# Four weight staging slots, layer outputs overlaid on the staging buffer, index scratch moved into the embedding buffer and index conversion split in two

A Trainium2 kernel in raw Bass, reviewed for correctness before it was run.

## The reference

~~~python
import numpy as np
import jax
import jax.numpy as jnp
def _softmax(x, axis=-1):
    return jax.nn.softmax(x, axis=axis)
def _gelu(x):
    return jax.nn.gelu(x, approximate=True)
def _silu(x):
    return jax.nn.silu(x)
def _sigmoid(x):
    return jax.nn.sigmoid(x)
def _layernorm(x, axis=-1, eps=1e-05):
    m = jnp.mean(x, axis=axis, keepdims=True)
    v = jnp.var(x, axis=axis, keepdims=True)
    return (x - m) / jnp.sqrt(v + eps)
def _scatter_add(tgt, idx, src, axis=0):
    return tgt.at[idx].add(src)
def _segment_sum(src, seg, n):
    return jax.ops.segment_sum(src, seg, n)
kernel_name = 'mk_rec_standalone_d1_rec_r8_72999e'
def setup_inputs(seed: int=0):
    np.random.seed(seed)
    _w = jnp.asarray
    def _rec_inputs():
        import jax
        import jax.numpy as jnp
        _rk = jax.random.key(seed)
        r_ids = jnp.stack([jax.random.randint(jax.random.fold_in(jax.random.fold_in(_rk, 1), 0), (2048,), 449, 999945, jnp.int32), jax.random.randint(jax.random.fold_in(jax.random.fold_in(_rk, 1), 1), (2048,), 18, 999839, jnp.int32), jax.random.randint(jax.random.fold_in(jax.random.fold_in(_rk, 1), 2), (2048,), 611, 999903, jnp.int32), jax.random.randint(jax.random.fold_in(jax.random.fold_in(_rk, 1), 3), (2048,), 200, 999716, jnp.int32), jax.random.randint(jax.random.fold_in(jax.random.fold_in(_rk, 1), 4), (2048,), 1, 999701, jnp.int32), jax.random.randint(jax.random.fold_in(jax.random.fold_in(_rk, 1), 5), (2048,), 64, 999919, jnp.int32), jax.random.randint(jax.random.fold_in(jax.random.fold_in(_rk, 1), 6), (2048,), 28, 999409, jnp.int32), jax.random.randint(jax.random.fold_in(jax.random.fold_in(_rk, 1), 7), (2048,), 49, 999881, jnp.int32), jax.random.randint(jax.random.fold_in(jax.random.fold_in(_rk, 1), 8), (2048,), 81, 999921, jnp.int32), jax.random.randint(jax.random.fold_in(jax.random.fold_in(_rk, 1), 9), (2048,), 341, 999959, jnp.int32), jax.random.randint(jax.random.fold_in(jax.random.fold_in(_rk, 1), 10), (2048,), 145, 999885, jnp.int32), jax.random.randint(jax.random.fold_in(jax.random.fold_in(_rk, 1), 11), (2048,), 1564, 999830, jnp.int32), jax.random.randint(jax.random.fold_in(jax.random.fold_in(_rk, 1), 12), (2048,), 427, 999549, jnp.int32), jax.random.randint(jax.random.fold_in(jax.random.fold_in(_rk, 1), 13), (2048,), 331, 999050, jnp.int32), jax.random.randint(jax.random.fold_in(jax.random.fold_in(_rk, 1), 14), (2048,), 3, 999906, jnp.int32), jax.random.randint(jax.random.fold_in(jax.random.fold_in(_rk, 1), 15), (2048,), 62, 999689, jnp.int32), jax.random.randint(jax.random.fold_in(jax.random.fold_in(_rk, 1), 16), (2048,), 30, 999653, jnp.int32), jax.random.randint(jax.random.fold_in(jax.random.fold_in(_rk, 1), 17), (2048,), 574, 999883, jnp.int32), jax.random.randint(jax.random.fold_in(jax.random.fold_in(_rk, 1), 18), (2048,), 275, 999449, jnp.int32), jax.random.randint(jax.random.fold_in(jax.random.fold_in(_rk, 1), 19), (2048,), 6, 999437, jnp.int32), jax.random.randint(jax.random.fold_in(jax.random.fold_in(_rk, 1), 20), (2048,), 171, 999767, jnp.int32), jax.random.randint(jax.random.fold_in(jax.random.fold_in(_rk, 1), 21), (2048,), 782, 999991, jnp.int32), jax.random.randint(jax.random.fold_in(jax.random.fold_in(_rk, 1), 22), (2048,), 11, 999726, jnp.int32), jax.random.randint(jax.random.fold_in(jax.random.fold_in(_rk, 1), 23), (2048,), 276, 999500, jnp.int32), jax.random.randint(jax.random.fold_in(jax.random.fold_in(_rk, 1), 24), (2048,), 29, 999909, jnp.int32), jax.random.randint(jax.random.fold_in(jax.random.fold_in(_rk, 1), 25), (2048,), 42, 124982, jnp.int32)], axis=1)
        return r_ids
    r_ids = _rec_inputs()
    def _L0_rec_setup():
        import jax, jax.numpy as jnp
        import numpy as np
        B, F, E, H = (512, 26, 64, 125000)
        D = F * E
        key = jax.random.key(seed)
        ks = jax.random.split(key, 12)
        s = 0.02
        return {'ids': jax.random.randint(ks[0], (B, F), 0, H), 'emb': jax.random.normal(ks[1], (H, E), jnp.float32) * s, 'cross_w': jax.random.normal(ks[2], (3, D), jnp.float32) * s, 'cross_b': jnp.zeros((3, D), jnp.float32), 'w1': jax.random.normal(ks[3], (D, 1024), jnp.float32) * s, 'b1': jnp.zeros((1024,), jnp.float32), 'w2': jax.random.normal(ks[4], (1024, 512), jnp.float32) * s, 'b2': jnp.zeros((512,), jnp.float32), 'w3': jax.random.normal(ks[5], (512, 256), jnp.float32) * s, 'b3': jnp.zeros((256,), jnp.float32), 'out_w': jax.random.normal(ks[6], (D + 256, 1), jnp.float32) * s, 'out_b': jnp.zeros((), jnp.float32)}
    _L0_rec_all = _L0_rec_setup()
    _L0_rec_in = {k: v for k, v in _L0_rec_all.items() if k in ('emb', 'cross_w', 'cross_b', 'w1', 'b1', 'w2', 'b2', 'w3', 'b3', 'out_w', 'out_b')}
    del _L0_rec_all
    return {'r_ids': r_ids, 'L0_rec_emb': _L0_rec_in['emb'], 'L0_rec_cross_w': _L0_rec_in['cross_w'], 'L0_rec_cross_b': _L0_rec_in['cross_b'], 'L0_rec_w1': _L0_rec_in['w1'], 'L0_rec_b1': _L0_rec_in['b1'], 'L0_rec_w2': _L0_rec_in['w2'], 'L0_rec_b2': _L0_rec_in['b2'], 'L0_rec_w3': _L0_rec_in['w3'], 'L0_rec_b3': _L0_rec_in['b3'], 'L0_rec_out_w': _L0_rec_in['out_w'], 'L0_rec_out_b': _L0_rec_in['out_b']}
def reference(r_ids, L0_rec_emb, L0_rec_cross_w, L0_rec_cross_b, L0_rec_w1, L0_rec_b1, L0_rec_w2, L0_rec_b2, L0_rec_w3, L0_rec_b3, L0_rec_out_w, L0_rec_out_b):
    import jax
    import jax.numpy as jnp
    def _L0_rec_ref(ids, emb, cross_w, cross_b, w1, b1, w2, b2, w3, b3, out_w, out_b):
        import jax, jax.numpy as jnp
        import numpy as np
        B, F, E, H = (512, 26, 64, 125000)
        D = F * E
        x0 = emb[ids].reshape(ids.shape[0], -1)
        x = x0
        for i in range(cross_w.shape[0]):
            s = x @ cross_w[i]
            x = x0 * s[:, None] + cross_b[i] + x
        h = jax.nn.relu(x0 @ w1 + b1)
        h = jax.nn.relu(h @ w2 + b2)
        h = jax.nn.relu(h @ w3 + b3)
        logit = jnp.concatenate([x, h], axis=1) @ out_w + out_b
        return jax.nn.sigmoid(logit)
    y = _L0_rec_ref(r_ids, L0_rec_emb, L0_rec_cross_w, L0_rec_cross_b, L0_rec_w1, L0_rec_b1, L0_rec_w2, L0_rec_b2, L0_rec_w3, L0_rec_b3, L0_rec_out_w, L0_rec_out_b)
    return y
_drawn_inputs = setup_inputs
def setup_inputs(seed=0):
    import zlib
    import numpy as np
    out = dict(_drawn_inputs(seed))
    spreads = {'L0_rec_cross_b': (0.0, 0.8),
     'L0_rec_b1': (0.0, 0.8),
     'L0_rec_b2': (0.0, 0.8),
     'L0_rec_b3': (0.0, 0.494)}
    factors = {'L0_rec_emb': 8.0,
     'L0_rec_cross_w': 8.0,
     'L0_rec_w1': 8.0,
     'L0_rec_w2': 8.0,
     'L0_rec_w3': 8.0}
    for name, (base, spread) in spreads.items():
        noise = np.random.default_rng([zlib.crc32(name.encode()), seed]).standard_normal(out[name].shape)
        drawn = base * np.exp(spread * noise) if base else spread * noise
        out[name] = jnp.asarray(drawn.astype(out[name].dtype))
    for name, factor in factors.items():
        out[name] = (out[name] * factor).astype(out[name].dtype)
    return out
~~~

## The kernel before

This version passed the check below.

~~~python
import concourse.bass as bass
from concourse import mybir
from contextlib import ExitStack
def dcn_ranker_kernel(nc, r_ids, emb, cross_w, cross_b, w1, b1, w2, b2, w3, b3, out_w, out_b, out):
    F32 = mybir.dt.float32
    F32R = mybir.dt.float32r
    I32 = mybir.dt.int32
    ALU = mybir.AluOpType
    ACT = mybir.ActivationFunctionType
    P = 128
    B, F = r_ids.shape
    H, E = emb.shape
    D = F * E
    N1, N2, N3 = w1.shape[1], w2.shape[1], w3.shape[1]
    CROSS = cross_w.shape[0]
    TILES = B // P
    K1, K2, K3 = D // P, N1 // P, N2 // P
    VECS = CROSS + 1
    W1C = N1 + VECS
    FPK = P // E
    GK = 4
    GROUPS = [list(range(k, min(k + GK, K1))) for k in range(0, K1, GK)]
    NG = len(GROUPS)
    NF = [len(g) * FPK for g in GROUPS]
    F0 = [g[0] * FPK for g in GROUPS]
    cut = -(-W1C // 3)
    cut += cut % 2
    PIECES = [(0, cut), (cut, W1C - (W1C - cut) // 2), (W1C - (W1C - cut) // 2, W1C)]
    assert all((b - a) % 2 == 0 and 256 <= b - a <= 512 for a, b in PIECES)
    HB = N1 // P // 2
    assert N1 % P == 0 and N2 == 4 * P and N3 <= 512 and NG % 2 == 0 and HB * P <= 512
    STAGE = N1
    W2K, W3K = STAGE // N2, STAGE // N3
    LOADS = [("w1", k, 1) for k in range(K1)]
    LOADS += [("w2", k, W2K) for k in range(0, K2, W2K)]
    LOADS += [("w3", k, W3K) for k in range(0, K3, W3K)]
    SLOTS = 2
    W1_SPLIT, W2_SPLIT, W3_SPLIT = K1, K1 + K2 // W2K, len(LOADS)
    ctx = ExitStack()
    with ctx:
        def sb(name, shape, dt=F32):
            return ctx.enter_context(nc.sbuf_tensor(name, shape, dt))
        def pb(name):
            return ctx.enter_context(nc.psum_tensor(name, [P, 512], F32))
        def sem(name):
            return ctx.enter_context(nc.semaphore(name))
        w1_hi, w1_lo = sb("w1_hi", [P, K1, W1C], F32R), sb("w1_lo", [P, K1, W1C], F32R)
        w2_hi, w2_lo = sb("w2_hi", [P, K2, N2], F32R), sb("w2_lo", [P, K2, N2], F32R)
        w3_hi, w3_lo = sb("w3_hi", [P, K3, N3], F32R), sb("w3_lo", [P, K3, N3], F32R)
        stage = sb("stage", [P, SLOTS, STAGE])
        b1_rows, b2_rows, b3_rows = sb("b1_rows", [P, N1]), sb("b2_rows", [P, N2]), sb("b3_rows", [P, N3])
        out_w_rows = sb("out_w_rows", [P, N3])
        out_b_rows = sb("out_b_rows", [P, 1])
        x_raw = sb("x_raw", [P, D])
        xT_hi, xT_lo = sb("xT_hi", [P, K1, P], F32R), sb("xT_lo", [P, K1, P], F32R)
        h1 = sb("h1", [P, N1])
        h1T_hi, h1T_lo = sb("h1T_hi", [P, K2, P], F32R), sb("h1T_lo", [P, K2, P], F32R)
        h2 = sb("h2", [P, N2])
        h2T_hi, h2T_lo = sb("h2T_hi", [P, K3, P], F32R), sb("h2T_lo", [P, K3, P], F32R)
        h3 = sb("h3", [P, N3])
        ids = sb("ids", [P, TILES * F], I32)
        idx = sb("idx", [P, TILES * F], I32)
        tile_idx = sb("tile_idx", [P, F], I32)
        clamped, wrap = h1[:, 0:TILES * F], h1[:, 512:512 + TILES * F]
        VR = (2 * CROSS + 1) * K1
        vec_rows = sb("vec_rows", [VR, P])
        vec_cols = sb("vec_cols", [P, VR])
        identity = sb("identity", [P, P])
        ones = sb("ones", [P, P])
        bias_sums = sb("bias_sums", [P, CROSS, K1])
        products = sb("products", [P, K1])
        partials = sb("partials", [P, CROSS])
        consts = sb("consts", [P, CROSS])
        dots = sb("dots", [P, TILES, VECS])
        h3_dots = sb("h3_dots", [P, TILES])
        scale = sb("scale", [P, TILES])
        term = sb("term", [P, TILES])
        logits = sb("logits", [P, TILES])
        result = sb("result", [P, TILES])
        table = sb("table", [P, 1])
        l1_bank = [pb(f"l1_bank{i}") for i in range(3)]
        l23_bank = pb("l23_bank")
        x_bank = [pb(f"x_bank{i}") for i in range(2)]
        h_bank = [pb(f"h_bank{i}") for i in range(2)]
        ids_loaded = sem("ids_loaded")
        vecs_loaded = sem("vecs_loaded")
        rows_loaded = sem("rows_loaded")
        stage_loaded = [sem(f"stage_loaded{i}") for i in range(SLOTS)]
        hi_split = sem("hi_split")
        weights_split = sem("weights_split")
        identity_set = sem("identity_set")
        ones_set = sem("ones_set")
        vecs_transposed = sem("vecs_transposed")
        vec_cols_ready = sem("vec_cols_ready")
        cross_hi_ready = sem("cross_hi_ready")
        cross_ready = sem("cross_ready")
        partials_ready = sem("partials_ready")
        consts_summed = sem("consts_summed")
        gathered = [sem(f"gathered{g}") for g in range(NG)]
        gather_begun = sem("gather_begun")
        idx_ready = sem("idx_ready")
        x_transposed = sem("x_transposed")
        xT_hi_ready = sem("xT_hi_ready")
        xT_ready = sem("xT_ready")
        l1_done = sem("l1_done")
        h1_ready = sem("h1_ready")
        h1_transposed = sem("h1_transposed")
        h1T_hi_ready = sem("h1T_hi_ready")
        h1T_ready = sem("h1T_ready")
        l2_done = sem("l2_done")
        h2_ready = sem("h2_ready")
        h2_transposed = sem("h2_transposed")
        h2T_hi_ready = sem("h2T_hi_ready")
        h2T_ready = sem("h2T_ready")
        l3_done = sem("l3_done")
        h3_ready = sem("h3_ready")
        h3_read = sem("h3_read")
        chained = sem("chained")
        logits_ready = sem("logits_ready")
        result_ready = sem("result_ready")
        stored = sem("stored")
        block = ctx.enter_context(nc.Block())
        @block.sync
        def _(sync):
            sync.dma_start(ids[:, :], r_ids.rearrange("(p t) f -> p (t f)", p=P)).then_inc(ids_loaded, 16)
            for n, (name, k, m) in enumerate(LOADS):
                if n >= SLOTS:
                    sync.wait_ge(weights_split, n - SLOTS + 1)
                src = {"w1": w1, "w2": w2, "w3": w3}[name][k * P:(k + m) * P, :]
                dst = stage[:, n % SLOTS, :]
                if m > 1:
                    src = src.rearrange("(m p) c -> p m c", m=m)
                    dst = dst.rearrange("p (m c) -> p m c", m=m)
                sync.dma_start(dst, src).then_inc(stage_loaded[n % SLOTS], 16)
            sync.wait_ge(result_ready, 1)
            sync.dma_start(out[:, 0].rearrange("(p t) -> p t", p=P), result[:, :]).then_inc(stored, 16)
            sync.wait_ge(stored, 16)
        @block.gpsimd
        def _(pool):
            pool.memset(identity[:, :], 0.0).then_inc(identity_set, 1)
            pool.wait_ge(identity_set, 1)
            pool.affine_select(out=identity[:, :], in_=identity[:, :], compare_op=ALU.not_equal, fill=1.0,
                               base=0, pattern=[[-1, P]], channel_multiplier=1).then_inc(identity_set, 1)
            pool.memset(ones[:, :], 1.0).then_inc(ones_set, 1)
            with pool.Fori(0, TILES) as t:
                for g in range(NG):
                    pool.wait_ge(idx_ready, NG * t + g + 1)
                    pool.sem_inc(gather_begun, 1)
                    for f in range(F0[g], F0[g] + NF[g]):
                        pool.indirect_dma_start(
                            out=x_raw[:, f * E:(f + 1) * E], out_offset=None, in_=emb,
                            in_offset=bass.IndirectOffsetOnAxis(ap=tile_idx[:, f:f + 1], axis=0),
                        ).then_inc(gathered[g], 16)
        @block.scalar
        def _(act):
            act.dma_start(vec_rows[0:CROSS * K1, :], cross_w.rearrange("v (k p) -> (v k) p", p=P)).then_inc(vecs_loaded, 16)
            act.dma_start(vec_rows[CROSS * K1:VECS * K1, :],
                          out_w[0:D, 0].rearrange("(k p) -> k p", p=P)).then_inc(vecs_loaded, 16)
            act.dma_start(vec_rows[VECS * K1:VR, :], cross_b.rearrange("v (k p) -> (v k) p", p=P)).then_inc(vecs_loaded, 16)
            for rows, src in ((b1_rows, b1), (b2_rows, b2), (b3_rows, b3), (out_b_rows, out_b)):
                act.dma_start(rows[:, :], src.rearrange("(o n) -> o n", o=1).broadcast_to([P, src.shape[0]])).then_inc(rows_loaded, 16)
            act.dma_start(out_w_rows[:, :],
                          out_w[D:D + N3, 0].rearrange("(o n) -> o n", o=1).broadcast_to([P, N3])).then_inc(rows_loaded, 16)
            act.wait_ge(ones_set, 1)
            act.activation(table[:, :], ones[:, 0:1], ACT.Sigmoid)
            def split_hi(n):
                name, k, m = LOADS[n]
                act.wait_ge(stage_loaded[n % SLOTS], 16 * (n // SLOTS + 1))
                dst = {"w1": w1_hi, "w2": w2_hi, "w3": w3_hi}[name][:, k:k + m, 0:STAGE // m]
                src = stage[:, n % SLOTS, :].rearrange("p (m c) -> p m c", m=m)
                act.activation(dst, src, ACT.Copy).then_inc(hi_split, 1)
            def x_hi(t, g):
                act.wait_ge(x_transposed, NG * t + g + 1)
                ks, n = GROUPS[g], len(GROUPS[g])
                act.activation(xT_hi[:, ks[0]:ks[0] + n, :].rearrange("p k b -> p (k b)"),
                               x_bank[g % 2][:, 0:n * P], ACT.Copy).then_inc(xT_hi_ready, 1)
            def h1_hi(t):
                for half in range(2):
                    act.wait_ge(h1_transposed, 2 * t + half + 1)
                    act.activation(h1T_hi[:, half * HB:(half + 1) * HB, :].rearrange("p k b -> p (k b)"),
                                   h_bank[half][:, 0:HB * P], ACT.Relu).then_inc(h1T_hi_ready, 1)
            def h2_hi(t):
                act.wait_ge(h2_transposed, t + 1)
                act.activation(h2T_hi[:, :, :].rearrange("p k b -> p (k b)"), h_bank[0][:, 0:K3 * P],
                               ACT.Relu).then_inc(h2T_hi_ready, 1)
            def step(t, first=False, second=False, last=False):
                for g in range(NG):
                    if first:
                        for k in GROUPS[g]:
                            split_hi(k)
                        if g == 0:
                            x_hi(0, 0)
                    if g < NG - 1:
                        x_hi(t, g + 1)
                    elif first:
                        for n in range(W1_SPLIT, len(LOADS)):
                            split_hi(n)
                        x_hi(t + 1, 0)
                    elif not last:
                        x_hi(t + 1, 0)
                    if g == 0 and not first and not second:
                        h2_hi(t - 2)
                h1_hi(t)
            act.wait_ge(vecs_transposed, 1)
            act.activation(vec_cols[:, :], h_bank[0][:, 0:VR], ACT.Copy).then_inc(vec_cols_ready, 1)
            act.wait_ge(vec_cols_ready, 1)
            act.activation(w1_hi[:, :, N1:W1C], vec_cols[:, 0:VECS * K1].rearrange("p (v k) -> p k v", v=VECS),
                           ACT.Copy).then_inc(cross_hi_ready, 1)
            step(0, first=True)
            step(1, second=True)
            with act.Fori(2, TILES - 1) as t:
                step(t)
            step(TILES - 1, last=True)
            h2_hi(TILES - 2)
            h2_hi(TILES - 1)
            act.wait_ge(logits_ready, 1)
            act.activation(result[:, :], logits[:, :], ACT.Sigmoid).then_inc(result_ready, 1)
        @block.vector
        def _(dve):
            links = [0]
            def link(instruction):
                links[0] += 1
                instruction.then_inc(chained, 1)
                dve.wait_ge(chained, links[0])
            def split_lo(n):
                name, k, m = LOADS[n]
                dve.wait_ge(hi_split, n + 1)
                hi, lo = {"w1": (w1_hi, w1_lo), "w2": (w2_hi, w2_lo), "w3": (w3_hi, w3_lo)}[name]
                src = stage[:, n % SLOTS, :].rearrange("p (m c) -> p m c", m=m)
                dve.tensor_tensor(lo[:, k:k + m, 0:STAGE // m], src, hi[:, k:k + m, 0:STAGE // m].bitcast(F32),
                                  ALU.subtract).then_inc(weights_split, 1)
            def copy_idx(t, g):
                dve.tensor_copy(tile_idx[:, F0[g]:F0[g] + NF[g]], idx[:, bass.ds(t * F + F0[g], NF[g])]).then_inc(idx_ready, 1)
            def x_lo(t, g, next_tile=True):
                dve.wait_ge(xT_hi_ready, NG * t + g + 1)
                ks, n = GROUPS[g], len(GROUPS[g])
                dve.tensor_tensor(xT_lo[:, ks[0]:ks[0] + n, :].rearrange("p k b -> p (k b)"), x_bank[g % 2][:, 0:n * P],
                                  xT_hi[:, ks[0]:ks[0] + n, :].rearrange("p k b -> p (k b)").bitcast(F32),
                                  ALU.subtract).then_inc(xT_ready, 1)
                if next_tile:
                    copy_idx(t + 1, g)
            def relu_lo(bank, cols, hi, lo, done):
                dve.scalar_tensor_tensor(out=lo, in0=bank[:, 0:cols], scalar=0.0, in1=hi.bitcast(F32),
                                         op0=ALU.max, op1=ALU.subtract).then_inc(done, 1)
            def l1_out(t):
                dve.wait_ge(l1_done, t + 1)
                for (a, b), bank in zip(PIECES, l1_bank):
                    e = min(b, N1)
                    last = dve.tensor_tensor(h1[:, a:e], bank[:, 0:e - a], b1_rows[:, a:e], ALU.add)
                a = PIECES[-1][0]
                dve.tensor_copy(dots[:, bass.ds(t, 1), :].rearrange("p t v -> p (t v)"),
                                l1_bank[-1][:, N1 - a:W1C - a]).then_inc(h1_ready, 1)
            def l2_out(t):
                dve.wait_ge(l2_done, t + 1)
                dve.tensor_tensor(h2[:, :], l23_bank[:, 0:N2], b2_rows[:, :], ALU.add).then_inc(h2_ready, 1)
            def l3_out(t):
                dve.wait_ge(l3_done, t + 1)
                dve.tensor_tensor(h3[:, :], l23_bank[:, 0:N3], b3_rows[:, :], ALU.add).then_inc(h3_ready, 1)
                dve.wait_ge(h3_ready, t + 1)
                dve.scalar_tensor_tensor(out=h3[:, :], in0=h3[:, :], scalar=0.0, in1=out_w_rows[:, :], op0=ALU.max,
                                         op1=ALU.mult, accum_out=h3_dots[:, bass.ds(t, 1)]).then_inc(h3_read, 1)
            def h1_lo(t):
                for half in range(2):
                    dve.wait_ge(h1T_hi_ready, 2 * t + half + 1)
                    part = slice(half * HB, (half + 1) * HB)
                    relu_lo(h_bank[half], HB * P, h1T_hi[:, part, :].rearrange("p k b -> p (k b)"),
                            h1T_lo[:, part, :].rearrange("p k b -> p (k b)"), h1T_ready)
            def h2_lo(t):
                dve.wait_ge(h2T_hi_ready, t + 1)
                relu_lo(h_bank[0], K3 * P, h2T_hi[:, :, :].rearrange("p k b -> p (k b)"),
                        h2T_lo[:, :, :].rearrange("p k b -> p (k b)"), h2T_ready)
            def cross_consts():
                b = vec_cols[:, VECS * K1:VR].rearrange("p (v k) -> p v k", v=CROSS)
                link(dve.tensor_copy(bias_sums[:, 0, :], b[:, 0, :]))
                for i in range(1, CROSS):
                    link(dve.tensor_tensor(bias_sums[:, i, :], bias_sums[:, i - 1, :], b[:, i, :], ALU.add))
                for i in range(CROSS):
                    link(dve.tensor_tensor_reduce(out=products[:, :], in0=bias_sums[:, i, :],
                                                  in1=vec_cols[:, (i + 1) * K1:(i + 2) * K1], scale=1.0, scalar=0.0,
                                                  op0=ALU.mult, op1=ALU.add, accum_out=partials[:, i:i + 1]))
                dve.tensor_copy(products[:, 0:1], partials[:, 0:1]).then_inc(partials_ready, 1)
                dve.wait_ge(consts_summed, 1)
                link(dve.tensor_copy(consts[:, :], h_bank[1][:, 0:CROSS]))
            def step(t, first=False, second=False, before_last=False, last=False):
                for g in range(NG):
                    if first:
                        for k in GROUPS[g]:
                            split_lo(k)
                        if g == 0:
                            x_lo(0, 0)
                    if g < NG - 1:
                        x_lo(t, g + 1, next_tile=not last)
                    elif first:
                        for n in range(W1_SPLIT, len(LOADS)):
                            split_lo(n)
                        x_lo(t + 1, 0)
                    elif not last:
                        x_lo(t + 1, 0, next_tile=not before_last)
                    if g == 0 and not first and not second:
                        h2_lo(t - 2)
                    if g == 1 and not first and not second:
                        l3_out(t - 2)
                l1_out(t)
                if not first:
                    l2_out(t - 1)
                h1_lo(t)
            dve.wait_ge(ids_loaded, 16)
            link(dve.tensor_scalar(clamped, ids[:, :], float(-H), float(H - 1), ALU.max, ALU.min))
            link(dve.tensor_scalar(wrap, clamped, 0.0, float(H), ALU.is_lt, ALU.mult))
            link(dve.tensor_tensor(idx[:, :], clamped, wrap, ALU.add))
            for g in range(NG):
                copy_idx(0, g)
            dve.wait_ge(cross_hi_ready, 1)
            dve.tensor_tensor(w1_lo[:, :, N1:W1C], vec_cols[:, 0:VECS * K1].rearrange("p (v k) -> p k v", v=VECS),
                              w1_hi[:, :, N1:W1C].bitcast(F32), ALU.subtract).then_inc(cross_ready, 1)
            cross_consts()
            dve.wait_ge(rows_loaded, 5 * 16)
            step(0, first=True)
            step(1, second=True)
            T = TILES - 1
            with dve.Fori(2, T - 1) as t:
                step(t)
            step(T - 1, before_last=True)
            step(T, last=True)
            h2_lo(T - 1)
            l3_out(T - 1)
            l2_out(T)
            h2_lo(T)
            l3_out(T)
            link(dve.tensor_scalar(scale[:, :], dots[:, :, 0], 1.0, None, ALU.add))
            for i in range(1, CROSS):
                link(dve.tensor_tensor(term[:, :], scale[:, :], dots[:, :, i], ALU.mult))
                link(dve.scalar_tensor_tensor(out=scale[:, :], in0=term[:, :], scalar=consts[:, i - 1:i], in1=scale[:, :],
                                              op0=ALU.add, op1=ALU.add))
            link(dve.tensor_tensor(term[:, :], scale[:, :], dots[:, :, CROSS], ALU.mult))
            dve.wait_ge(h3_read, TILES)
            link(dve.scalar_tensor_tensor(out=term[:, :], in0=term[:, :], scalar=consts[:, CROSS - 1:CROSS],
                                          in1=h3_dots[:, :], op0=ALU.add, op1=ALU.add))
            dve.tensor_scalar(logits[:, :], term[:, :], out_b_rows[:, 0:1], None, ALU.add).then_inc(logits_ready, 1)
        @block.tensor
        def _(pe):
            def three_passes(bank_of, hi, lo, w_hi, w_lo, k, last_k):
                for n, (x, w) in enumerate(((hi, w_hi), (hi, w_lo), (lo, w_hi))):
                    for bank, a, b in bank_of:
                        done = pe.matmul(bank[:, 0:b - a], x[:, k, :], w[:, k, a:b],
                                         start=(k == 0 and n == 0), stop=(k == last_k and n == 2))
                return done
            def transpose_x(t, g):
                if not (isinstance(t, int) and NG * t + g < 2):
                    pe.wait_ge(xT_ready, NG * t + g - 1)
                pe.wait_ge(gathered[g], 16 * NF[g] * (t + 1))
                for i, k in enumerate(GROUPS[g]):
                    done = pe.transpose(x_bank[g % 2][:, i * P:(i + 1) * P], x_raw[:, k * P:(k + 1) * P], identity[:, :])
                done.then_inc(x_transposed, 1)
            def l1(t, g, first=False):
                if g == 0 and not first:
                    pe.wait_ge(h1_ready, t)
                pe.wait_ge(xT_ready, NG * t + g + 1)
                for k in GROUPS[g]:
                    if first:
                        pe.wait_ge(weights_split, k + 1)
                    done = three_passes([(l1_bank[i], a, b) for i, (a, b) in enumerate(PIECES)],
                                        xT_hi, xT_lo, w1_hi, w1_lo, k, K1 - 1)
                if g == NG - 1:
                    done.then_inc(l1_done, 1)
            def transpose_h1(t):
                pe.wait_ge(h1_ready, t + 1)
                for half in range(2):
                    for i in range(HB):
                        k = half * HB + i
                        done = pe.transpose(h_bank[half][:, i * P:(i + 1) * P], h1[:, k * P:(k + 1) * P], identity[:, :])
                    done.then_inc(h1_transposed, 1)
            def l2(t, first=False, reread=True):
                if first:
                    pe.wait_ge(weights_split, W2_SPLIT)
                if reread:
                    pe.wait_ge(h3_ready, t)
                pe.wait_ge(h1T_ready, 2 * t + 2)
                for k in range(K2):
                    done = three_passes([(l23_bank, 0, N2)], h1T_hi, h1T_lo, w2_hi, w2_lo, k, K2 - 1)
                done.then_inc(l2_done, 1)
            def transpose_h2(t):
                pe.wait_ge(h2_ready, t + 1)
                pe.wait_ge(h1T_ready, 2 * t + 3)
                transpose_h2_now()
            def transpose_h2_now():
                for i in range(K3):
                    done = pe.transpose(h_bank[0][:, i * P:(i + 1) * P], h2[:, i * P:(i + 1) * P], identity[:, :])
                done.then_inc(h2_transposed, 1)
            def l3(t):
                pe.wait_ge(h2T_ready, t + 1)
                for k in range(K3):
                    done = three_passes([(l23_bank, 0, N3)], h2T_hi, h2T_lo, w3_hi, w3_lo, k, K3 - 1)
                done.then_inc(l3_done, 1)
            def step(t, first=False, second=False, last=False):
                for g in range(NG):
                    if first:
                        l1(t, g, first)
                    if g < NG - 1:
                        transpose_x(t, g + 1)
                    elif not last:
                        transpose_x(t + 1, 0)
                    if not first:
                        l1(t, g)
                    if g == 0 and not first and not second:
                        transpose_h2(t - 2)
                    if g == 1 and not first and not second:
                        l3(t - 2)
                if not first:
                    l2(t - 1, first=second, reread=not second)
                transpose_h1(t)
            pe.wait_ge(identity_set, 2)
            pe.wait_ge(vecs_loaded, 3 * 16)
            pe.transpose(h_bank[0][:, 0:VR], vec_rows[:, :], identity[0:VR, 0:VR]).then_inc(vecs_transposed, 1)
            pe.wait_ge(ones_set, 1)
            pe.wait_ge(partials_ready, 1)
            pe.matmul(h_bank[1][:, 0:CROSS], ones[:, :], partials[:, :], start=True, stop=True).then_inc(consts_summed, 1)
            pe.wait_ge(cross_ready, 1)
            transpose_x(0, 0)
            step(0, first=True)
            step(1, second=True)
            with pe.Fori(2, TILES - 1) as t:
                step(t)
            T = TILES - 1
            step(T, last=True)
            transpose_h2(T - 1)
            l3(T - 1)
            l2(T)
            pe.wait_ge(h2_ready, T + 1)
            transpose_h2_now()
            l3(T)
_INS = ["r_ids", "L0_rec_emb", "L0_rec_cross_w", "L0_rec_cross_b", "L0_rec_w1", "L0_rec_b1", "L0_rec_w2", "L0_rec_b2",
        "L0_rec_w3", "L0_rec_b3", "L0_rec_out_w", "L0_rec_out_b"]
def kernel(**inputs):
    import numpy as _np
    import concourse.bacc as _bacc
    from concourse import mybir as _mybir
    from concourse.bass_utils import run_bass_kernel_spmd as _run
    nc = _bacc.Bacc("TRN2", target_bir_lowering=False, num_devices=1)
    arrays, args = {}, []
    for name in _INS:
        a = _np.ascontiguousarray(inputs[name])
        if a.ndim == 0:
            a = a.reshape(1)
        arrays[f"in_{name}"] = a
        args.append(nc.dram_tensor(f"in_{name}", a.shape, _mybir.dt.from_np(a.dtype), kind="ExternalInput").ap())
    rows = inputs["r_ids"].shape[0]
    args.append(nc.dram_tensor("out_0", (rows, 1), _mybir.dt.float32, kind="ExternalOutput").ap())
    dcn_ranker_kernel(nc, *args)
    r = _run(nc, [arrays], core_ids=[0])
    return r.results[0]["out_0"]
~~~

## The change

The change deepens the weight staging ring from two slots to four, so that weight DMAs run further ahead of the hi/lo splits. To pay for this in SBUF, `h1`, `h2` and `h3` become views of staging slots 2 and 3, which are idle once all weights are split. The scratch for index clamping moves from `h1` into the tail of `x_raw`. Indices for tile 0 are converted first, so the first embedding gather starts before the other tiles' indices are ready.

~~~diff
--- before.py
+++ after.py
@@ -33,9 +33,9 @@
     W2K, W3K = STAGE // N2, STAGE // N3
     LOADS = [("w1", k, 1) for k in range(K1)]
     LOADS += [("w2", k, W2K) for k in range(0, K2, W2K)]
     LOADS += [("w3", k, W3K) for k in range(0, K3, W3K)]
-    SLOTS = 2
+    SLOTS = 4
     W1_SPLIT, W2_SPLIT, W3_SPLIT = K1, K1 + K2 // W2K, len(LOADS)
     ctx = ExitStack()
     with ctx:
         def sb(name, shape, dt=F32):
@@ -47,22 +47,21 @@
         w1_hi, w1_lo = sb("w1_hi", [P, K1, W1C], F32R), sb("w1_lo", [P, K1, W1C], F32R)
         w2_hi, w2_lo = sb("w2_hi", [P, K2, N2], F32R), sb("w2_lo", [P, K2, N2], F32R)
         w3_hi, w3_lo = sb("w3_hi", [P, K3, N3], F32R), sb("w3_lo", [P, K3, N3], F32R)
         stage = sb("stage", [P, SLOTS, STAGE])
+        h1, h2, h3 = stage[:, 2, :], stage[:, 3, 0:N2], stage[:, 3, N2:N2 + N3]
         b1_rows, b2_rows, b3_rows = sb("b1_rows", [P, N1]), sb("b2_rows", [P, N2]), sb("b3_rows", [P, N3])
         out_w_rows = sb("out_w_rows", [P, N3])
         out_b_rows = sb("out_b_rows", [P, 1])
         x_raw = sb("x_raw", [P, D])
         xT_hi, xT_lo = sb("xT_hi", [P, K1, P], F32R), sb("xT_lo", [P, K1, P], F32R)
-        h1 = sb("h1", [P, N1])
         h1T_hi, h1T_lo = sb("h1T_hi", [P, K2, P], F32R), sb("h1T_lo", [P, K2, P], F32R)
-        h2 = sb("h2", [P, N2])
         h2T_hi, h2T_lo = sb("h2T_hi", [P, K3, P], F32R), sb("h2T_lo", [P, K3, P], F32R)
-        h3 = sb("h3", [P, N3])
         ids = sb("ids", [P, TILES * F], I32)
         idx = sb("idx", [P, TILES * F], I32)
         tile_idx = sb("tile_idx", [P, F], I32)
-        clamped, wrap = h1[:, 0:TILES * F], h1[:, 512:512 + TILES * F]
+        assert D - 2 * TILES * F >= NF[0] * E
+        clamped, wrap = x_raw[:, D - TILES * F:D], x_raw[:, D - 2 * TILES * F:D - TILES * F]
         VR = (2 * CROSS + 1) * K1
         vec_rows = sb("vec_rows", [VR, P])
         vec_cols = sb("vec_cols", [P, VR])
         identity = sb("identity", [P, P])
@@ -303,13 +302,18 @@
                 l1_out(t)
                 if not first:
                     l2_out(t - 1)
                 h1_lo(t)
+            def to_indices(a, b):
+                c, w = clamped[:, a:b], wrap[:, a:b]
+                link(dve.tensor_scalar(c, ids[:, a:b], float(-H), float(H - 1), ALU.max, ALU.min))
+                link(dve.tensor_scalar(w, c, 0.0, float(H), ALU.is_lt, ALU.mult))
+                link(dve.tensor_tensor(idx[:, a:b], c, w, ALU.add))
             dve.wait_ge(ids_loaded, 16)
-            link(dve.tensor_scalar(clamped, ids[:, :], float(-H), float(H - 1), ALU.max, ALU.min))
-            link(dve.tensor_scalar(wrap, clamped, 0.0, float(H), ALU.is_lt, ALU.mult))
-            link(dve.tensor_tensor(idx[:, :], clamped, wrap, ALU.add))
-            for g in range(NG):
+            to_indices(0, F)
+            copy_idx(0, 0)
+            to_indices(F, TILES * F)
+            for g in range(1, NG):
                 copy_idx(0, g)
             dve.wait_ge(cross_hi_ready, 1)
             dve.tensor_tensor(w1_lo[:, :, N1:W1C], vec_cols[:, 0:VECS * K1].rearrange("p (v k) -> p k v", v=VECS),
                               w1_hi[:, :, N1:W1C].bitcast(F32), ALU.subtract).then_inc(cross_ready, 1)
~~~

## The check

The check is the build for the chip, then a run in the instruction-level simulator with its race detector on. The run must end, and the outputs must be finite and agree with the reference within bounds. The ways it can end:

A. it passes
B. a data race: two accesses to the same memory (SBUF, PSUM or DRAM) that nothing orders, a PSUM bank conflict among them
C. a semaphore race: a wait that different increments can meet, or an increment or clear that is not ordered with a wait and can change what the wait sees
D. deadlock or hang: instructions wait on each other for ever, whether the build finds the cycle, the simulator stops, or the run times out
E. NaN or inf turns up in an output or on the way
F. wrong values: finite, but they differ from the reference by more than the check allows
G. a read of memory that was never written or still holds another tile's data, or an access out of bounds
H. the build refuses the kernel: no space, an operand or instruction that the hardware rules do not allow, or a check of the builder such as low-precision accumulation
I. the chip stops the program with an error

## The review, before the run

The sizes are TILES=16, F=26, D=1664, K1=13 and NG=4, with NF=[8,8,8,2]. `LOADS` holds 13+4+1=18 entries.

**Staging ring.** Load n goes to slot n%4 after `sync.wait_ge(weights_split, n - SLOTS + 1)`, which is n-3. That count is reached by `split_lo(n-4)`, the slot's previous reader. `split_lo` itself waited on `hi_split`, so ACT's read is also finished. Each `stage_loaded[s]` has one DMA in flight, and ACT's threshold `16 * (n // SLOTS + 1)` matches. Safe.

**`h1` over slot 2.** Slot 2 receives loads 2, 6, 10 and 14.
- The first `h1` write is `l1_out(0)`, which DVE reaches only after `split_lo(17)` in `step(0, first=True)`.
- DVE has then waited for `hi_split` 18, so load 14's DMA and ACT's `split_hi(14)` are ordered before the write.
- DVE's own read in `split_lo(14)` has no semaphore path to that write. `l1_done` 1 implies only `weights_split` ≥ 13, and load 17 implies only ≥ 14, while `split_lo(14)` is increment 15.
- This is therefore a write after a read on one strict FIFO engine. Splits 15 to 17, `x_lo(1,0)` and `copy_idx(2,0)` lie between, and the reader consumes its input before those run. The hazard that needs a semaphore on one engine is read after write. This place deserves the least trust.

**`h2` and `h3` over slot 3.** The slot's last load is 15.
- `l2_out(0)` waits for `l2_done`, and `l2(0)` waited for `weights_split` ≥ 17, so `split_lo(15)` is covered.
- `h3` comes later still. Columns 0:512 and 512:768 are disjoint.
- Steady-state ordering through `h1_ready`, `h2_ready` and `h3_ready` is unchanged.

**Scratch in `x_raw`.** `wrap` is columns 832:1248 and `clamped` is 1248:1664.
- Group 0 gathers into 0:512, which is disjoint; the new assert gives 832 ≥ 512. It may run during the second `to_indices`.
- Groups 1 to 3 write 512:1664 and do overlap the scratch. Pool waits for `idx_ready` ≥ 2, 3 and 4, raised by `copy_idx(0, 1..3)`.
- Those follow the second `to_indices`, whose last instruction reads the scratch and is linked through `chained`. The gathers therefore start after that read.
- The earlier version already overlapped a gather into one column range with transposes of another, so disjoint columns of `x_raw` are not a conflict.

**Indices.** `to_indices(0, F)` produces idx columns 0:26, all that the four tile-0 copies read. The second call produces 26:416. All six operations are linked, so each read after write on DVE has its wait. `copy_idx(0,0)` reads columns 0:8, which the second call does not write. The `idx_ready` increments keep the order the Pool loop expects, 4t+g+1. Arithmetic and dtypes are as before, with scratch still fp32.

**SBUF space.** Removing the three tensors saves 7 KiB and two slots add 8 KiB.
- The large parts per partition are w1 106,912 bytes, w2 32,768, w3 8,192, stage 16,384, bias and output rows about 8,196, x_raw 6,656, xT 13,312, h1T 8,192 and h2T 4,096.
- With the small tensors the sum is about 210,850 bytes. The Trainium skill's SBUF page gives 224 KiB minus 16 KiB of descriptor scratch, which is 212,992. About 2.1 KB remains, enough for padding the small tensors.

**Access patterns.** `h1`, `h2`, `h3`, `clamped` and `wrap` are now slices of slices. The old code already slices an SBUF view again (`b[:, i, :]`) and uses `stage[:, n % SLOTS, :]` as a two-dimensional operand. All start at partition 0 with dim 0 stepping one row of the parent tensor.

**Deadlock.** Sync waits for less than before. ACT, DVE and PE keep their order, and group 0's gather needs only `idx_ready` 1. No new cycle.

**Uninitialised reads.** `h1` is fully written by three pieces (0:344, 344:686, 686:1024) before it is transposed. Every `x_raw` column is gathered before PE reads it. PSUM use is untouched.

Chances: A 83%, B 9%, C 1%, D 1%, E 0.5%, F 1.5%, G 1%, H 2.5%, I 0.5%.

Forecast: A.

## The result

The version failed with a data race.

~~~text
RaceCondition: Single-core race (core 0)
WRITE(stage) without proper synchronization with prior op READ(stage) which is DVE instruction #45, but this WRITE is only synchronized with DVE instructions through #44.
Prior Instruction I-417 : DVE TensorTensor wait:S[hi_split]>=15 out=[dt.float32r@w2_lo_set+1024:[[4096, 128], [1, 1024]]] in=[dt.float32@stage_set+2048:[[4096, 128], [1, 1024]], dt.float32@w2_hi_set+1024:[[4096, 128], [1, 1024]]] op=AluOpType.subtract  update:S[weights_split]++1
Current Instruction I-428 : DVE TensorTensor wait:S[l1_done]>=1 out=[dt.float32@stage_set+2048:[[4096, 128], [1, 344]]] in=[dt.float32@l1_bank0_set:[[512, 128], [1, 344]], dt.float32@b1_rows_set:[[1024, 128], [1, 344]]] op=AluOpType.add 
~~~

## The repair

A later version passed the same check. Against the failing version:

~~~diff
--- before.py
+++ after.py
@@ -241,7 +241,9 @@
             def relu_lo(bank, cols, hi, lo, done):
                 dve.scalar_tensor_tensor(out=lo, in0=bank[:, 0:cols], scalar=0.0, in1=hi.bitcast(F32),
                                          op0=ALU.max, op1=ALU.subtract).then_inc(done, 1)
-            def l1_out(t):
+            def l1_out(t, first=False):
+                if first:
+                    dve.wait_ge(weights_split, len(LOADS))
                 dve.wait_ge(l1_done, t + 1)
                 for (a, b), bank in zip(PIECES, l1_bank):
                     e = min(b, N1)
@@ -299,7 +301,7 @@
                         h2_lo(t - 2)
                     if g == 1 and not first and not second:
                         l3_out(t - 2)
-                l1_out(t)
+                l1_out(t, first)
                 if not first:
                     l2_out(t - 1)
                 h1_lo(t)
~~~

## Which parts matter

Each of these was run through the same check:

- only the part of the repair at lines 244 to 244 (from `def l1_out(t):`) of the failing version: failed with a data race, as before

## Why

**The fault.** The change made `h1` a view of a staging slot: `h1, h2, h3 = stage[:, 2, :], stage[:, 3, 0:N2], stage[:, 3, N2:N2 + N3]`. Slot 2 starts at column 2048 of `stage`, the offset in both instructions of the message. DVE now reads that slot as weights in `split_lo` and later writes it as `h1` in `l1_out`. No semaphore path leads from the last such read to the first such write.

**The read.** `LOADS` holds 13 entries for w1, 4 for w2 and 1 for w3. With four slots, slot 2 takes loads 2, 6, 10 and 14. Load 14 is `("w2", 2, 2)`. `split_lo(14)` waits for `hi_split` 15 and writes `w2_lo` from column 2·512 = 1024, as the message prints. Its completion is increment 15 of `weights_split`.

**The write.** The first `l1_out(0)` instruction writes 344 columns of `h1`, the first piece, after `dve.wait_ge(l1_done, t + 1)` with value 1. Apart from the early instructions closed by `link`, what DVE knows at that point about its own completed instructions comes through other engines:

- `l1_done` 1: PE waited for `weights_split` up to 13, which is `split_lo(12)`, and for `xT_ready` 4.
- `hi_split` 18, waited for in `split_lo(17)`: ACT had seen load 17 land, and sync had issued load 17 after `weights_split` 17 − 4 + 1 = 14, which is `split_lo(13)`.
- `xT_hi_ready` 5, waited for in `x_lo(1, 0)`: this leads back to `transpose_x(1, 0)` and to the gather behind it, which reach only DVE instructions earlier than `split_lo(13)`, and, through ACT's earlier wait for load 17, to `split_lo(13)` again.

The best of these is increment 14. `split_lo(13)` is directly followed by `split_lo(14)` in DVE's code, which matches "only synchronized with DVE instructions through #44" against a read at #45. Program order on DVE did not count as ordering for the check.

**Why the earlier version was clean.** There `h1` was its own tensor, and its early use as index scratch was closed by `link`. The staging slots were rewritten only by DMAs that wait on `weights_split`.

**The repair.** `l1_out` gains `dve.wait_ge(weights_split, len(LOADS))` when `first` is true, and the first trip passes the flag. Only `split_lo` increments `weights_split`, once for each of 18 loads. The value 18 therefore means that every `split_lo` read of `stage` has completed. All 18 increments precede the wait in DVE's code, so the wait cannot block for ever. It is a true completion wait, so it cures the missing order.

Both hunks are needed. With only the hunk at `def l1_out(t):`, the call remains `l1_out(t)`, `first` stays false and no wait is emitted; that run failed with a data race as before. The changed call, `l1_out(t, first)`, switches the wait on. That call alone was not run; it would hand `l1_out` an argument that the old definition does not take.

One wait is enough because later `h1` writes follow it in DVE's stream and no staging read comes after it. `h2` and `h3` lie in slot 3, whose last read is `split_lo(15)`, increment 16. `l2(0)` already waited for `weights_split` 17 before `l2_done`, so they did not depend on the repair.

**Not settled.** A wait for 15 would by the count cover this pair, but was not run. The message reports one pair only; the later pieces of `l1_out` write the same slot and had no better ordering.

## On a chip

Harm on a chip is unlikely but not excluded. The Trainium skill's PSUM page calls the VectorE queue strict FIFO, and in the code five DVE instructions stand between the read and the write: `split_lo(15)` to `split_lo(17)`, `x_lo(1, 0)` and `copy_idx(2, 0)`. The skill's VectorE page measures stale data between two DVE instructions only for a read after a write, gone with one intervening DVE op; it does not measure a write after a read, and nothing here was run on a chip.

## The review in hindsight

The review found the exact pair and the exact arithmetic, then chose another letter. It wrote that "DVE's own read in `split_lo(14)` has no semaphore path to that write", with load 17 implying "only ≥ 14, while `split_lo(14)` is increment 15". Those are the figures behind the tool's #44 and #45.

The step that went wrong is "The hazard that needs a semaphore on one engine is read after write." That fits what was measured to go stale on silicon, but it was applied to a check that includes a race detector, without establishing that the detector accepts queue order for a write after a read. That measurement covers read after write and does not clear the other direction.

The code gave a warning: DVE waits on its own `chained` semaphore through `link` between its uses of `products` and of `term`. The new overlay was a DVE-to-DVE reuse with no such wait, and the review's own count left it open by one increment. By that count the suspicion had not been closed by any line, yet B received 9%.

The closing of the ring, the `x_raw` scratch, the SBUF space and slot 3 held up: the repaired version leaves them unchanged and passes.

## What to carry to other kernels

When a buffer is overlaid on another to save space, list the last reader of the old use and the first writer of the new one, also when both sit on the same engine. Then count which semaphore value the writer has really observed, through every engine on the way, and compare it with the reader's own increment. In a hand-synchronised kernel under this race detector, queue order between two VectorE instructions did not close a write after a read; a wait on the reader's completion semaphore did. If a repair adds a flag, check that the call site passes it, since the definition alone changed nothing here.
